# A change to a kernel

A Trainium2 kernel in raw Bass. Each change is traced through the code before it is run; then its result is given, and at the end why.

## The inputs

The reference program's inputs, by name, type and shape:

~~~text
L0_attn_a_x: float32 [2, 512, 256]
L0_attn_a_block_values: float32 [128, 64, 64, 16]
L0_attn_a_cols: int32 [128]
L0_attn_a_rows: int32 [128]
L0_attn_b_Wq: float32 [2048, 256]
L0_attn_b_Wk: float32 [512, 256]
L0_attn_b_Wv: float32 [512, 256]
L0_attn_b_Wo: float32 [256, 2048]
L0_attn_b_q_scale: float32 [128]
L0_attn_b_k_scale: float32 [128]
L0_ffn_gate_w: float32 [16, 256]
L0_ffn_w13: float32 [16, 352, 256]
L0_ffn_w2: float32 [16, 256, 176]
L0_ffn_sw13: float32 [704, 256]
L0_ffn_sw2: float32 [256, 352]
~~~

## The kernel

This version passes the check below. Parts that the changes do not touch are left out, as marked.

~~~python
from contextlib import ExitStack
import concourse.bass as bass
from concourse import mybir
F32 = mybir.dt.float32
F32R = mybir.dt.float32r
BF16 = mybir.dt.bfloat16
I32 = mybir.dt.int32
ALU = mybir.AluOpType
ACT = mybir.ActivationFunctionType
AX_X = mybir.AxisListType.X
P = 128
B, C, D = 2, 512, 256
NT = B * C // P
GC = C // P
KH = D // P
# ... lines 16 to 31 left out
NU = B * REP
NQ = C // P
# ... lines 34 to 116 left out
def conv_phase(nc, cm, pm, ps, ins, following, prefetch, first_weights):
    with ExitStack() as ctx:
# ... lines 119 to 430 left out
        def tensor(t):
# ... lines 432 to 450 left out
            def products(st, c, r, half=None, last=False, apart=False):
                w, tap = pair_index(c, 2 * r), st * 2
                batch = slice(0, B) if half is None else slice(half, half + 1)
# ... lines 454 to 544 left out
def attention_weights(cm, pm):
# ... lines 546 to 549 left out
    s = {n: cm(f"qkv_{n}") for n in ("w_in", "wq_hi_done", "wq_lo_done", "wkv_hi_done", "wkv_lo_done")}
    def views(raw):
        both = raw[:].rearrange("p (k f) -> p k f", k=KH)
# ... lines 553 to 555 left out
    def round_q(a, raw):
# ... lines 557 to 563 left out
    return dict(parts=(q_hi, q_lo, kv_hi, kv_lo), s=s, round_kv=round_kv, round_q=round_q, low_kv=low_kv, low_q=low_q)
def ffn_phase(nc, cm, pm, ps, ins, tag, factors, turn_banks, unfinished, prefetched, following, qkv, first_weights, ended, closing, out):
    with ExitStack() as ctx:
        sb = lambda n, s, d: ctx.enter_context(nc.sbuf_tensor(f"{tag}_{n}", s, d))
        xt_hi, xt_lo, xt_hi_done, xt_done, ln = layernorm_engines(tag, factors, [ps[i] for i in turn_banks], 0 if unfinished["turned"] else 2, unfinished["added"],
                                                               ctx, nc, cm, pm, ps)
        WC = KH * 2 * P
        wraw = [sb(f"wraw{i}", [P, WC + D], F32) for i in range(2)]
# ... lines 572 to 582 left out
        qkv_raw = sb("qkv_raw", [P, KH * (REP + 2) * HD], F32) if qkv is not None else None
# ... lines 584 to 600 left out
        w_in = [cm(f"{tag}_w_in{i}") for i in range(2)]
        X = pm["X"]
        pg, pu, py = ps[0:4:2], ps[1:4:2], ps[4:8]
# ... lines 604 to 609 left out
        def sync(sp):
            def load(m, slot, w13, w2, rows):
                sp.dma_start(wraw[slot][:, 0:KH * 2 * rows], w13).then_inc(w_in[slot], 16)
                sp.dma_start(wraw[slot][0:rows, WC:WC + D], w2).then_inc(w_in[slot], 16)
# ... lines 614 to 619 left out
            if qkv is not None:
                sp.dma_start(qkv_raw[:], ins["wqkv"][0]).then_inc(qkv["s"]["w_in"], 16)
# ... lines 622 to 630 left out
            if out is not None:
# ... lines 632 to 649 left out
        def columns(part):
            return (slice(0, HALF), 0) if part is None else (slice(part * HALF // 2, (part + 1) * HALF // 2), part)
        def raw_views(m, slot, rows):
            if isinstance(m, int) and m == 0:
                return pm["first_w"][:, 0:FIRST_W2], pm["first_w"][0:rows, FIRST_W2:FIRST_W2 + D]
            return wraw[slot][:, 0:KH * 2 * rows], wraw[slot][0:rows, WC:WC + D]
        def scalar(a):
            def round_w13(m, slot, use, rows, reuse):
                if use is not None:
                    a.wait_ge(w_in[slot], 32 * (use - (slot == 0)))
# ... lines 660 to 705 left out
            ln["scalar"](a, (0,))
            ln["scalar"](a, (1,))
# ... lines 708 to 725 left out
            if qkv is not None:
                a.wait_ge(qkv["s"]["w_in"], 16)
                qkv["round_q"](a, qkv_raw)
            round_h(n + 1, 1, 3, P, True)
            silu(n + 2, 0, P, True)
            if qkv is not None:
                qkv["round_kv"](a, qkv_raw)
# ... lines 733 to 737 left out
            if qkv is not None:
                a.activation(table[:], pm["ones"][:], ACT.Exp)
        def gpsimd(g):
# ... lines 741 to 756 left out
            def scale_set(n, half, st, part=None):
# ... lines 758 to 760 left out
                if part is None:
# ... lines 762 to 792 left out
            if following is not None:
                qkv["low_q"](g, qkv_raw, 0)
            scale_set(n + 2, 0, 1)
            if following is not None:
                qkv["low_kv"](g, qkv_raw, 0)
            for part in range(2):
                scale_set(n + 3, 1, 1, part)
            if following is not None:
# ... lines 801 to 817 left out
        def vector(v):
            unfinished["finish"](v, ln["low_half"])
            ln["low_half"](v, 1)
# ... lines 821 to 907 left out
            if following is not None:
# ... lines 909 to 916 left out
            if following is not None:
# ... lines 918 to 921 left out
        def tensor(t):
# ... lines 923 to 936 left out
            def gate_up(n, half, m, slot, rows, reuse):
# ... lines 938 to 954 left out
                for gu, q, out_rows, w, x in products:
                    if isinstance(n, int) and n == 0 and gu == 0 and q == 2 * KH + (KH - 1) * unfinished["turned"]:
                        ln["tensor"](t, 1)
# ... lines 958 to 999 left out
            if not unfinished["turned"]:
                ln["tensor"](t, 0)
# ... lines 1002 to 1047 left out
def attention_phase(nc, cm, pm, ps, ins, factors, unfinished, qkv, following, prefetch, first_weights, ended):
    with ExitStack() as ctx:
        sb = lambda n, s, d: ctx.enter_context(nc.sbuf_tensor(f"at_{n}", s, d))
        xt_hi, xt_lo, xt_hi_done, xt_done, ln = layernorm_engines("at", factors, [ps[i] for i in (4, 6, 5, 7)], 3, unfinished["added"], ctx, nc, cm, pm,
                                                               ps)
        GW = (REP + 2) * HD
        wraw = sb("wraw", [P, KH * GW], F32)
        wq_hi, wq_lo, wkv_hi, wkv_lo = qkv["parts"]
# ... lines 1056 to 1073 left out
        s = {n: cm(f"at_{n}") for n in (
            "scale_in", "scale_ready", "o_in", "acc_free", "wo_hi_done", "wo_lo_done", "kv_ready", "ksum_done", "ksum_eps_done", "krs_done", "kn_done", "kt_ready",
            "kt_hi_done", "kt_lo_done", "v_hi_done", "v_lo_done", "q_ready", "q_rows_done", "qsq_done", "qt_ready",
            "qt_hi_done", "qt_lo_done", "qk_eps_ready", "qrs_done", "s_ready", "max_done", "bias_done", "exp_done", "rec_done",
            "prob_done", "pt_ready", "pt_hi_done", "pt_lo_done", "o_ready", "ot_hi_done", "ot_lo_done", "y_ready")}
        s.update(qkv["s"])
        X = pm["X"]
        S_BANK = ((0, 0), (0, P), (1, 0), (2, 0))
        AHEAD = NQ + 1
        HALVES = [HD >> i for i in range(1, HD.bit_length())]
        QSQ_STEPS = 2 + len(HALVES)
        Q_BANK, T_BANK, O_BANK = 3, 4, 7
        Y_BANKS = {False: (4, 5, 6, 7), True: (3, 0, 6, 7)}
        KV_BANK = (0, 1, 2, 3)
        FIRST_KV_BANK, FIRST_KT_BANK, FIRST_Q_BANK = (0, 1, 4, 5), (2, 7), (3, 2, 6, 3)
        T_CUTS = (0, TOFF[1], TOFF[2], TOFF[4])
        def opening(g):
            return isinstance(g, int) and g == 0
        def kv_bank(g, q):
            return ps[FIRST_KV_BANK[q] if opening(g) else KV_BANK[q]]
        def kt_bank(g, b):
            return ps[FIRST_KT_BANK[b] if opening(g) else b]
        def tile_at(k):
            n = AHEAD + k
            return n, n // NQ % B, n % NQ
        def has_tile(k, last):
            return k < NU and not (last and k + AHEAD >= B * NQ)
        def steps_of(k):
            return (k if k < NU else None, k - 1 if 1 <= k <= NU else None, k - 2 if 2 <= k <= NU else None,
                    k + 1 if k + 1 < NU else None)
        def sync(sp):
            ended(sp)
            sp.dma_start(scales[:, 0:1], ins["q_scale"].rearrange("(d a) -> d a", a=1)).then_inc(s["scale_in"], 16)
            sp.dma_start(scales[:, 1:2], ins["k_scale"].rearrange("(d a) -> d a", a=1)).then_inc(s["scale_in"], 16)
            sp.dma_start(oraw[:], ins["wo"][0]).then_inc(s["o_in"], 16)
            prefetch[0](sp)
            with sp.Fori(1, NKV) as g:
                sp.wait_ge(s["wkv_lo_done"], g)
                sp.wait_ge(s["wq_lo_done"], g)
                sp.dma_start(wraw[:], ins["wqkv"][bass.ds(g, 1)].rearrange("a p f -> (a p) f")).then_inc(s["w_in"], 16)
                sp.wait_ge(s["wo_lo_done"], g * 2)
                sp.dma_start(oraw[:], ins["wo"][bass.ds(g, 1)].rearrange("a p f -> (a p) f")).then_inc(s["o_in"], 16)
        def scalar(a):
            def round_kv_weights(g):
                a.wait_ge(s["w_in"], g * 16 + 16)
                qkv["round_kv"](a, wraw)
            def square_keys(g, banks):
                for q in banks:
                    a.wait_ge(s["kv_ready"], g * 4 + (q + 1))
                    kv = kv_bank(g, q)[:].rearrange("p (t f) -> p t f", t=2)
                    for j in range(2):
                        tt = 2 * q + j
                        a.activation(ksq[:, tt, :], kv[:, j, 0:HD], ACT.Square, accum_out=ksum[:, tt:tt + 1])\
                         .then_inc(s["ksum_done"], 1)
            def round_values(g, banks=range(4)):
                for q in banks:
                    kv = kv_bank(g, q)[:].rearrange("p (t f) -> p t f", t=2)
                    a.activation(v_hi[:, 2 * q:2 * q + 2, :], kv[:, :, HD:2 * HD], ACT.Copy).then_inc(s["v_hi_done"], 1)
            def copy_rows(g, n, b, j, bank=Q_BANK):
                a.wait_ge(s["q_ready"], g * B * NQ + (n + 1))
                a.activation(q_rows[:, b, j, :], ps[bank][:], ACT.Copy).then_inc(s["q_rows_done"], 1)
            def query(g, u):
                a.wait_ge(s["qt_ready"], g * NU + (u + 1))
                a.activation(qt_hi[:, u % 2, :], ps[Q_BANK][:], ACT.Copy).then_inc(s["qt_hi_done"], 1)
            def round_keys(g, b):
                a.wait_ge(s["kt_ready"], g * B + (b + 1))
                a.activation(kt_hi[:, b, :], kt_bank(g, b)[:], ACT.Copy, scale=kq_scale[:, 0:1]).then_inc(s["kt_hi_done"], 1)
            def open_group(g):
                for b in range(B):
                    round_keys(g, b)
                query(g, 0)
            def output(g, u):
                a.wait_ge(s["o_ready"], g * NU + (u + 1))
                a.activation(ot_hi[:, u, :], ps[O_BANK][:], ACT.Copy).then_inc(s["ot_hi_done"], 1)
# ... lines 1148 to 1158 stand in the diff
                            n = P * (j + 1)
                            a.activation(prob[:, sl, POFF[j]:POFF[j + 1]], ps[bank][:, col:col + n], ACT.Exp,
                                         bias=sbias[:, sl, j:j + 1],
                                         scale=qrs[:, score // REP, score % REP, j:j + 1],
# ... lines 1163 to 1170 stand in the diff
                        output(g, value)
                    if turn is not None:
                        for c in range(3):
                            a.wait_ge(s["pt_ready"], g * 3 * NU + (3 * turn + c + 1))
                            n = T_CUTS[c + 1] - T_CUTS[c]
                            a.activation(pt_hi[:, turn % 2, T_CUTS[c]:T_CUTS[c + 1]], ps[T_BANK + c][:, 0:n], ACT.Copy)\
                             .then_inc(s["pt_hi_done"], 1)
                    if k == 1:
                        a.wait_ge(s["o_in"], g * 16 + 16)
                        a.wait_ge(s["acc_free"], g * 4 + 4)
                        a.activation(wo_hi[:].rearrange("p h d -> p (h d)"), oraw[:], ACT.Copy)\
# ... lines 1182 to 1191 stand in the diff
                    square_keys(g + 1, (2, 3))
                else:
                    first_weights["round"](a)
                output(g, NU - 1)
                if not last:
                    round_values(g + 1)
                    open_group(g + 1)
                    group_steps(g + 1, (0,), False)
            ln["scalar"](a, (0,))
# ... lines 1201 to 1210 stand in the diff
            copy_rows(0, NQ, 1, 0)
            square_keys(0, (2, 3))
            round_values(0, (2, 3))
            group_steps(0, (0,), False)
            with a.Fori(0, NKV - 1) as g:
                group(g, False)
            group(NKV - 1, True)
            a.activation(pm["spare"][:], ones[:], ACT.Silu)
        def gpsimd(p):
            def key_factors(g, batches=range(B)):
                for b in batches:
                    part = slice(b * NQ, (b + 1) * NQ)
                    p.wait_ge(s["ksum_eps_done"], g * B + (b + 1))
                    p.tensor_tensor(krs[:, part], ksum_eps[:, part], pm["minus_half"][:, part], ALU.pow)\
                     .then_inc(s["krs_done"], 1)
            def query_factors(g, n, b, j):
                n = g * B * NQ + n
                p.wait_ge(s["q_rows_done"], n + 1)
                if not isinstance(n, int) or n >= 1:
                    p.wait_ge(s["qrs_done"], n)
                rows = q_rows[:, b, j, :].rearrange("p (h d) -> p h d", h=REP)
                p.tensor_tensor(qsq[:], rows, rows, ALU.mult).then_inc(s["qsq_done"], 1)
                for i, width in enumerate(HALVES):
                    p.wait_ge(s["qsq_done"], n * QSQ_STEPS + (i + 1))
                    p.tensor_tensor(qsq[:, :, 0:width], qsq[:, :, 0:width], qsq[:, :, width:2 * width], ALU.add)\
                     .then_inc(s["qsq_done"], 1)
                p.wait_ge(s["qsq_done"], n * QSQ_STEPS + QSQ_STEPS - 1)
                p.tensor_tensor(qsq[:, :, 0], qsq[:, :, 0], qk_eps[:], ALU.add).then_inc(s["qsq_done"], 1)
                p.wait_ge(s["qsq_done"], (n + 1) * QSQ_STEPS)
                p.tensor_tensor(qrs[:, b, :, j], qsq[:, :, 0], pm["minus_half"][:, 0:REP], ALU.pow)\
                 .then_inc(s["qrs_done"], 1)
            def behind_probabilities(g, u):
                p.wait_ge(s["prob_done"], g * NU * NQ + NQ * (u + 1))
            def low_output_weights(g, part):
                p.wait_ge(s["wo_hi_done"], g + 1)
                heads = slice(part * REP // 2, (part + 1) * REP // 2)
                cols = slice(heads.start * D, heads.stop * D)
                p.tensor_tensor(wo_lo[:, heads, :].rearrange("p h d -> p (h d)"), oraw[:, cols],
                                wo_hi[:, heads, :].rearrange("p h d -> p (h d)").bitcast(F32), ALU.subtract)\
                 .then_inc(s["wo_lo_done"], 1)
            def steps(g, ks, last):
                for k in ks:
                    if k in (3, 4):
                        behind_probabilities(g, k - 1)
                        low_output_weights(g, k - 3)
                    if has_tile(k, last):
                        query_factors(g, *tile_at(k))
                    if k == 2 and not last:
                        qkv["low_q"](p, wraw, g + 1)
                    if k == 5 and not last:
                        behind_probabilities(g, k - 1)
                        qkv["low_kv"](p, wraw, g + 1)
            def group(g, last):
                steps(g, range(2, NU), last)
                if not last:
                    key_factors(g + 1)
                    steps(g + 1, range(2), False)
            factors["powers"](p, 1)
            key_factors(0, (0,))
            p.memset(qk_eps[:], HD * QK_EPS).then_inc(s["qk_eps_ready"], 1)
            p.wait_ge(s["qk_eps_ready"], 1)
            for j in range(NQ):
                query_factors(0, j, 0, j)
            key_factors(0, (1,))
            query_factors(0, NQ, 1, 0)
# ... lines 1276 to 1282 left out
        def add_output(v, g, q, last=False):
# ... lines 1284 to 1293 left out
        def vector(v):
# ... lines 1295 to 1299 left out
            def normal_keys(g, b):
                v.wait_ge(s["krs_done"], g * B + (b + 1))
                for tt in range(b * NQ, (b + 1) * NQ):
                    if tt % 2 == 0:
                        v.wait_ge(s["v_hi_done"], g * 4 + (tt // 2 + 1))
                    kv = kv_bank(g, tt // 2)[:].rearrange("p (t f) -> p t f", t=2)
                    v.tensor_scalar(kn[:, tt, :], kv[:, tt % 2, 0:HD], krs[:, tt:tt + 1], None, ALU.mult)\
                     .then_inc(s["kn_done"], 1)
            def values_low(g, b):
                for q in (2 * b, 2 * b + 1):
                    kv = kv_bank(g, q)[:].rearrange("p (t f) -> p t f", t=2)
                    v.tensor_tensor(v_lo[:, 2 * q:2 * q + 2, :], kv[:, :, HD:2 * HD],
                                    v_hi[:, 2 * q:2 * q + 2, :].bitcast(F32), ALU.subtract)\
                     .then_inc(s["v_lo_done"], 1)
            def keys_and_values(g):
                for b in range(B):
                    normal_keys(g, b)
                    values_low(g, b)
            def query_low(g, u):
                v.wait_ge(s["qt_hi_done"], g * NU + (u + 1))
                v.tensor_tensor(qt_lo[:, u % 2, :], ps[Q_BANK][:], qt_hi[:, u % 2, :].bitcast(F32), ALU.subtract)\
                 .then_inc(s["qt_lo_done"], 1)
            def keys_low(g, b):
                v.wait_ge(s["kt_hi_done"], g * B + (b + 1))
                v.scalar_tensor_tensor(out=kt_lo[:, b, :], in0=kt_bank(g, b)[:], scalar=kq_scale[:, 0:1],
                                       in1=kt_hi[:, b, :].bitcast(F32), op0=ALU.mult, op1=ALU.subtract)\
                 .then_inc(s["kt_lo_done"], 1)
            def open_group(g):
                for b in range(B):
                    keys_low(g, b)
                query_low(g, 0)
            def output_low(g, u):
                v.wait_ge(s["ot_hi_done"], g * NU + (u + 1))
                v.tensor_tensor(ot_lo[:, u, :], ps[O_BANK][:], ot_hi[:, u, :].bitcast(F32),
                                ALU.subtract).then_inc(s["ot_lo_done"], 1)
            def transposed_low(g, u, cuts):
                for c in cuts:
                    v.wait_ge(s["pt_hi_done"], g * 3 * NU + (3 * u + c + 1))
                    n = T_CUTS[c + 1] - T_CUTS[c]
                    dst = slice(T_CUTS[c], T_CUTS[c + 1])
                    v.tensor_tensor(pt_lo[:, u % 2, dst], ps[T_BANK + c][:, 0:n],
                                    pt_hi[:, u % 2, dst].bitcast(F32), ALU.subtract)\
                     .then_inc(s["pt_lo_done"], 1)
            def maxima(g, u, tiles):
                sl = u % 2
                for j in tiles:
                    bank, col = S_BANK[j]
                    v.wait_ge(s["s_ready"], g * NU * NQ + (NQ * u + (NQ if j < 2 else NQ - j)))
                    v.tensor_reduce(smax[:, sl, j:j + 1], ps[bank][:, col:col + P * (j + 1)], AX_X, ALU.max)\
                     .then_inc(s["max_done"], 1)
                v.wait_ge(s["qrs_done"], g * NU + NQ * (u // REP + 1))
                v.wait_ge(s["max_done"], g * NU * NQ + (NQ * u + NQ - j))
                v.scalar_tensor_tensor(out=sbias[:, sl, j:j + 2], in0=smax[:, sl, j:j + 2], scalar=-1.0,
                                       in1=qrs[:, u // REP, u % REP, j:j + 2], op0=ALU.mult, op1=ALU.mult)\
                 .then_inc(s["bias_done"], 1)
            def probabilities(g, u, tiles=range(NQ)):
                sl = u % 2
                if 0 in tiles:
                    v.wait_ge(s["exp_done"], g * NU * NQ + NQ * (u + 1))
                    v.reciprocal(rrec[:, sl, :], rsum[:, sl, :]).then_inc(s["rec_done"], 1)
                    v.wait_ge(s["rec_done"], g * NU + (u + 1))
                for j in tiles:
                    pj = prob[:, sl, POFF[j]:POFF[j + 1]]
                    v.tensor_scalar(pj, pj, rrec[:, sl, j:j + 1], None, ALU.mult).then_inc(s["prob_done"], 1)
            def group_steps(g, ks, pending):
                for k in ks:
# ... lines 1366 to 1371 stand in the diff
                        maxima(g, score, (3, 2))
                    if first:
                        normal_keys(g, 1)
                    if k == 1:
                        probabilities(g, 0, (2, 3))
                    if value is not None:
                        transposed_low(g, value, (1,))
                    if score is not None:
                        maxima(g, score, (1, 0))
                    if value is not None:
                        transposed_low(g, value, (2,))
                    if first:
                        values_low(g, 1)
                    if second:
# ... lines 1386 to 1399 stand in the diff
                group_steps(g, range(2, NU + 1), False)
                if not last:
                    key_sums(g + 1, 0)
                transposed_low(g, NU - 1, (0, 1, 2))
                if not last:
                    key_sums(g + 1, 1)
                output_low(g, NU - 1)
                if not last:
                    keys_and_values(g + 1)
                for q in range(2):
                    add_output(v, g, q, last)
                if not last:
                    open_group(g + 1)
                if last:
                    v.wait_ge(s["acc_free"], g * 4 + 6)
                    following["statistics"](v, range(HT))
                    following["variances"](v, 0)
                add_output(v, g, 2, last)
                if not last:
                    group_steps(g + 1, (0, 1), True)
                else:
                    v.wait_ge(s["acc_free"], g * 4 + 7)
                    following["statistics"](v, range(HT, NT - 2))
                    following["variances"](v, 1)
                    following["normalize"](v, 0)
                    following["normalize"](v, 1)
            unfinished["finish"](v, ln["low_half"])
            v.wait_ge(s["scale_in"], 32)
# ... lines 1428 to 1435 stand in the diff
            key_sums(0, 1)
            group_steps(0, (0, 1), False)
            with v.Fori(0, NKV - 1) as g:
                v.wait_ge(s["acc_free"], g * 4 + 4)
                group(g, False)
            v.wait_ge(s["acc_free"], 4 * NKV)
            group(NKV - 1, True)
        def tensor(t):
            def triple(dst, lhs, rhs, start, stop, in_opened_bank=False):
                (lh, ll), (rh, rl) = lhs, rhs
                for q, (l, r) in enumerate(((lh, rh), (ll, rh), (lh, rl))):
                    m = t.matmul(dst, l, r, start=start and q == 0, stop=stop and q == 2,
                                 skip_group_check=in_opened_bank)
                return m
            def keys_and_values(g, banks):
                for q in banks:
                    for j in range(2):
                        tok = slice((2 * q + j) * P, (2 * q + j + 1) * P)
                        for k in range(KH):
                            m = triple(kv_bank(g, q)[:, j * 2 * HD:(j + 1) * 2 * HD],
                                       (xt_hi[:, k, tok], xt_lo[:, k, tok]),
                                       (wkv_hi[:, k, :], wkv_lo[:, k, :]), k == 0, k == KH - 1)
                    m.then_inc(s["kv_ready"], 1)
            def first_keys_and_values(banks, ready, between=None):
                def products(q, k, pairs, first, last):
                    steps = [(j, x, w) for j in range(2) for x, w in pairs]
                    for n, (j, x, w) in enumerate(steps):
                        tok = slice((2 * q + j) * P, (2 * q + j + 1) * P)
                        m = t.matmul(kv_bank(0, q)[:, j * 2 * HD:(j + 1) * 2 * HD], x[:, k, tok], w[:, k, :],
                                     start=first and n == 0, stop=last and n == len(steps) - 1,
                                     skip_group_check=True)
                    return m
                for k in range(KH):
                    t.wait_ge(xt_hi_done, ready + k + 1)
                    for q in banks:
                        products(q, k, ((xt_hi, wkv_hi), (xt_hi, wkv_lo)), k == 0, False)
                if between is not None:
                    between()
                for k in range(KH):
                    t.wait_ge(xt_done, ready + k + 1)
                    for q in banks:
                        m = products(q, k, ((xt_lo, wkv_hi),), False, k == KH - 1)
                        if k == KH - 1:
                            m.then_inc(s["kv_ready"], 1)
            def first_rows(tiles, low):
                for j in tiles:
                    tok = slice(j * P, (j + 1) * P)
                    steps = [(k, xt_lo, wq_hi) for k in range(KH)] if low else \
                            [(k, xt_hi, w) for k in range(KH) for w in (wq_hi, wq_lo)]
                    for n, (k, x, w) in enumerate(steps):
                        m = t.matmul(ps[FIRST_Q_BANK[j]][:], x[:, k, tok], w[:, k, :], start=not low and n == 0,
                                     stop=low and n == len(steps) - 1, skip_group_check=True)
                    if low:
                        m.then_inc(s["q_ready"], 1)
            def query_rows(b, j, bank=Q_BANK):
                tok = slice(b * C + j * P, b * C + (j + 1) * P)
                for k in range(KH):
                    m = triple(ps[bank][:], (xt_hi[:, k, tok], xt_lo[:, k, tok]),
                               (wq_hi[:, k, :], wq_lo[:, k, :]), k == 0, k == KH - 1)
                m.then_inc(s["q_ready"], 1)
            def rows_ahead(g, k):
                n, b, j = tile_at(k)
                t.wait_ge(s["qt_lo_done"], g * NU + min(k + 2, NU))
                t.wait_ge(s["q_rows_done"], g * B * NQ + n)
                if n == B * NQ:
                    t.wait_ge(s["wq_lo_done"], g + 2)
                query_rows(b, j)
            def turn_query(g, u, ready=None, last=False):
                b, h = divmod(u, REP)
                if ready is None:
                    ready = min(AHEAD + u - 1, B * NQ) if last else AHEAD + u - 1
                t.wait_ge(s["q_rows_done"], g * B * NQ + ready)
                for j in range(NQ):
                    m = t.transpose(ps[Q_BANK][:, j * P:(j + 1) * P], q_rows[:, b, j, h * HD:(h + 1) * HD], pm["ident"][:])
                m.then_inc(s["qt_ready"], 1)
            def turn_keys(g, b):
                if opening(g):
                    t.wait_ge(s["kn_done"], NQ * (b + 1))
                else:
                    t.wait_ge(s["v_lo_done"], g * 4 + (2 + b))
                for j in range(NQ):
                    m = t.transpose(kt_bank(g, b)[:, j * P:(j + 1) * P], kn[:, b * NQ + j, :], pm["ident"][:])
                m.then_inc(s["kt_ready"], 1)
            def open_group(g):
                for b in range(B):
                    turn_keys(g, b)
                t.wait_ge(s["v_lo_done"], g * 4 + 4)
                turn_query(g, 0)
            def group_steps(g, ks, last, pending=False):
                def scores(u):
                    b, sl = u // REP, u % 2
                    def open_bank(dst, mask):
                        t.matmul(dst, pm["ident_b"][:], mask, start=True, stop=False, skip_group_check=True)
                    def diagonal(j):
                        bank, col = S_BANK[j]
                        return ps[bank][:, col + j * P:col + (j + 1) * P]
                    if u >= 1:
                        t.wait_ge(s["exp_done"], g * NU * NQ + (NQ * (u - 1) + 1))
                    open_bank(diagonal(3), pm["causal"][:])
                    t.wait_ge(s["qt_lo_done"], g * NU + (u + 1))
                    for j in reversed(range(NQ)):
                        bank, col = S_BANK[j]
                        if j == 2:
                            open_bank(diagonal(2), pm["causal"][:])
                            if u >= 1:
                                t.wait_ge(s["exp_done"], g * NU * NQ + NQ * u)
                            open_bank(ps[S_BANK[0][0]][:].rearrange("p (a c) -> p a c", a=2)[:, :, 0:P],
                                      pm["causal"][:].unsqueeze(1).to_broadcast([P, 2, P]))
                        q = slice(j * P, (j + 1) * P)
                        n = P * (j + 1)
                        triple(ps[bank][:, col:col + n], (qt_hi[:, sl, q], qt_lo[:, sl, q]),
                               (kt_hi[:, b, 0:n], kt_lo[:, b, 0:n]), False, True, True).then_inc(s["s_ready"], 1)
                def transposes(u):
                    sl = u % 2
                    t.wait_ge(s["prob_done"], g * NU * NQ + NQ * (u + 1))
                    for i in range(NQ):
                        bank = T_BANK + min(i, 2)
                        if u >= 1 and i < 3:
                            t.wait_ge(s["pt_lo_done"], g * 3 * NU + (3 * (u - 1) + i + 1))
                        base = TOFF[i] - T_CUTS[min(i, 2)]
                        for j in range(i, NQ):
                            c = base + (j - i) * P
                            p0 = POFF[j] + i * P
                            m = t.transpose(ps[bank][:, c:c + P], prob[:, sl, p0:p0 + P], pm["ident"][:])
                        if i != 2:
                            m.then_inc(s["pt_ready"], 1)
                def values(u):
                    b, sl = u // REP, u % 2
                    if u >= 1:
                        t.wait_ge(s["ot_lo_done"], g * NU + u)
                    for i in range(NQ):
                        if i < 3:
                            t.wait_ge(s["pt_lo_done"], g * 3 * NU + (3 * u + i + 1))
                        src = slice(TOFF[i], TOFF[i + 1])
                        m = triple(ps[O_BANK][:, i * P:C], (v_hi[:, b * NQ + i, :], v_lo[:, b * NQ + i, :]),
                                   (pt_hi[:, sl, src], pt_lo[:, sl, src]), i == 0, i == NQ - 1)
# ... lines 1572 to 1581 stand in the diff
                        turn_keys(g, 1)
                        keep_busy(t, pm, ps[T_BANK + 2], 2)
                    if k == NU - 1 and last:
                        t.wait_ge(s["wo_lo_done"], g * 2 + 2)
                        t.wait_ge(s["qt_lo_done"], g * NU + NU)
                    if k >= NU - 1 and last:
                        project(g, 0, last, (k - (NU - 1),))
                    if k == 1:
                        t.wait_ge(s["acc_free"], g * 4 + 3)
                        t.wait_ge(s["v_lo_done"], g * 4 + 4)
                    if k == 2:
                        t.wait_ge(s["acc_free"], g * 4 + 4)
                        t.wait_ge(s["kt_lo_done"], g * B + B)
                    if k == NU and not last:
                        t.wait_ge(s["exp_done"], g * NU * NQ + NU * NQ)
                        t.wait_ge(s["wkv_lo_done"], g + 2)
                        keys_and_values(g + 1, (0, 1, 2))
                    if value is not None:
# ... lines 1600 to 1607 stand in the diff
                        keys_and_values(g + 1, (3,))
                    else:
                        t.wait_ge(s["exp_done"], g * NU * NQ + NU * NQ)
                        project(g, 1, last, (0,))
                    values(NU - 1)
                    if last:
                        project(g, 1, last, (1,))
            def project(g, q, last=False, tiles=(0, 1)):
                b, j0 = divmod(2 * q, NQ)
                t.wait_ge(s["ot_lo_done"], g * NU + (REP * (b + 1)))
                for j in tiles:
                    tok = slice((j0 + j) * P, (j0 + j + 1) * P)
                    for h in range(REP):
                        m = triple(ps[Y_BANKS[last][q]][:, j * D:(j + 1) * D],
                                   (ot_hi[:, b * REP + h, tok], ot_lo[:, b * REP + h, tok]),
                                   (wo_hi[:, h, :], wo_lo[:, h, :]), h == 0, h == REP - 1)
                if 1 in tiles:
                    m.then_inc(s["y_ready"], 1)
            def group(g, last):
                group_steps(g, range(2, NU + 1), last)
                t.wait_ge(s["wo_lo_done"], g * 2 + 2)
                t.wait_ge(s["pt_lo_done"], g * 3 * NU + 3 * NU)
                if last:
                    project(g, 2, last)
                    project(g, 3, last)
                else:
                    project(g, 0)
                    project(g, 1)
                    open_group(g + 1)
                    project(g, 2)
                    t.wait_ge(s["kt_lo_done"], g * B + 2 * B)
                    group_steps(g + 1, (0, 1), False, pending=True)
            ln["tensor"](t, 0)
            t.wait_ge(s["wkv_lo_done"], 1)
# ... lines 1642 to 1655 stand in the diff
            t.wait_ge(s["v_lo_done"], 2)
            t.wait_ge(s["kt_lo_done"], 1)
            group_steps(0, (0, 1), False)
            with t.Fori(0, NKV - 1) as g:
                group(g, False)
            group(NKV - 1, True)
    def ended_attention(e):
        e.wait_ge(s["y_ready"], 4 * NKV)
    def added(t):
        t.wait_ge(s["acc_free"], 4 * NKV + 4)
    return dict(finish=last_output, added=added, turned=False), ended_attention, (sync, scalar, gpsimd, vector, tensor)
def build(nc, ins, out):
    with ExitStack() as ctx:
        cm = lambda n: ctx.enter_context(nc.semaphore(n))
        sb = lambda n, s, d: ctx.enter_context(nc.sbuf_tensor(n, s, d))
        ps = [ctx.enter_context(nc.psum_tensor(f"bank{i}", [P, 512], F32)) for i in range(8)]
        pm = {
            "X": sb("X", [P, NT, D], F32),
            "xn": sb("xn", [P, NT, D], F32),
            "ident": sb("ident", [P, P], F32),
            "ident_b": sb("ident_b", [P, P], BF16),
            "causal": sb("causal", [P, P], BF16),
            "zeros": sb("zeros", [P, B * D], BF16),
            "ones": sb("ones", [P, 1], F32),
            "stats": sb("stats", [P, NT, 6], F32),
            "moments": sb("moments", [P, NT, 2], F32),
            "var_eps": sb("var_eps", [P, NT], F32),
            "rstd": sb("rstd", [P, NT], F32),
            "first_w": sb("first_w", [P, FIRST_W2 + D], F32),
            "spare": sb("spare", [P, 1], F32),
            "first_hi": sb("first_hi", [P, FIRST_W2], F32R),
            "first_lo": sb("first_lo", [P, FIRST_W2], F32R),
            "minus_half": sb("minus_half", [P, B * NCB], F32),
            "held": sb("held", [P, 4 * KH * REP * HD], F32R),
        }
        qkv = attention_weights(cm, pm)
        natural = tuple(range(NT))
        lower_rows_first = tuple(b * GC + r for pair in ((2, 3), (0, 1)) for b in range(B) for r in pair)
        half = slice(0, HT)
        factors = [layernorm_factors(tag, cm, pm, order, parts) for tag, order, parts in (
            ("f1", lower_rows_first, (half, slice(HT, NT, 2), slice(HT + 1, HT + 2), slice(HT + 3, NT))),
            ("at", natural, (half, slice(HT, NT))),
            ("f2", natural, (half, slice(HT, NT - 2), slice(NT - 2, NT))))]
        first_in = cm("first_in")
        def first_ffn(sp):
            rows = SHARED[0]
            sp.dma_start(pm["first_w"][:, 0:FIRST_W2], ins["sw13_0"]).then_inc(first_in, 16)
            sp.dma_start(pm["first_w"][0:rows, FIRST_W2:FIRST_W2 + D], ins["sw2"][0:rows, :]).then_inc(first_in, 16)
        prefetch = [(first_ffn, lambda e: e.wait_ge(first_in, 32)),
                    (first_ffn, lambda e: e.wait_ge(first_in, 64))]
        first = [first_ffn_weights(tag, cm, pm, prefetch[i][1]) for i, tag in enumerate(("f1", "f2"))]
        rest, ended, conv = conv_phase(nc, cm, pm, ps, ins, factors[0], prefetch[0], first[0])
        rest, ended, ffn1 = ffn_phase(nc, cm, pm, ps, ins, "f1", factors[0], (6, 7, 4, 5), rest, prefetch[0],
                                      factors[1], qkv, first[0], ended, ((0, 2), (1, 3)), None)
        rest, ended, attention = attention_phase(nc, cm, pm, ps, ins, factors[1], rest, qkv, factors[2], prefetch[1],
                                                 first[1], ended)
        rest, ended, ffn2 = ffn_phase(nc, cm, pm, ps, ins, "f2", factors[2], (4, 5, 6, 7), rest, prefetch[1],
                                      None, None, first[1], ended, ((0, 1), (2, 3)), out)
        block = ctx.enter_context(nc.Block())
        @block.sync
        def _(sp):
            conv[0](sp)
            ffn1[0](sp)
            attention[0](sp)
            ffn2[0](sp)
# ... lines 1721 to 1786 left out
~~~

## The check

Each version is built for the chip and then run in the instruction-level simulator with its race detector on. The run must end, and the outputs must be finite and agree with the reference within bounds. A version can fail by a data race, a semaphore race, a deadlock, NaN or inf, wrong values, a read of memory that it has not written, or a refusal by the build. The simulator fills memory that was never written with NaN and refuses most reads of bytes that still belong to an earlier tile.

## Change 1, to the kernel above

~~~diff
--- before.py
+++ after.py
@@ -1148,11 +1148,11 @@
             def group_steps(g, ks, last):
                 for k in ks:
                     score, turn, value, ahead = steps_of(k)
+                    if ahead is not None:
+                        query(g, ahead)
                     if score is not None:
                         sl = score % 2
                         for j in reversed(range(NQ)):
-                            if k <= 1 and j == 1:
-                                query(g, ahead)
                             if j % 2:
                                 a.wait_ge(s["bias_done"], g * 2 * NU + (2 * score + (NQ - j + 1) // 2))
                             bank, col = S_BANK[j]
@@ -1163,8 +1163,11 @@
                                          accum_out=rsum[:, sl, j:j + 1]).then_inc(s["exp_done"], 1)
                     if opening(g) and k == 0:
                         round_keys(g, 1)
-                    if ahead is not None and k > 1:
-                        query(g, ahead)
+                    if has_tile(k, last):
+                        copy_rows(g, *tile_at(k))
+                    if k == 2 and not last:
+                        a.wait_ge(s["w_in"], g * 16 + 32)
+                        qkv["round_q"](a, wraw)
                     if k == NU and not last:
                         square_keys(g + 1, (0, 1))
                     if value is not None:
@@ -1182,10 +1185,6 @@
                          .then_inc(s["wo_hi_done"], 1)
                     if k == 2 and not last:
                         round_kv_weights(g + 1)
-                    if has_tile(k, last):
-                        copy_rows(g, *tile_at(k))
-                    if k == 2 and not last:
-                        qkv["round_q"](a, wraw)
             def group(g, last):
                 group_steps(g, range(1, NU + 1), last)
                 if not last:
@@ -1201,10 +1200,10 @@
             square_keys(0, (0, 1))
             for j in range(2):
                 copy_rows(0, j, 0, j, FIRST_Q_BANK[j])
-            ln["scalar"](a, (1,))
+            round_values(0, (0, 1))
             for j in range(2, NQ):
                 copy_rows(0, j, 0, j, FIRST_Q_BANK[j])
-            round_values(0, (0, 1))
+            ln["scalar"](a, (1,))
             query(0, 0)
             a.wait_ge(s["scale_ready"], 1)
             round_keys(0, 0)
@@ -1366,6 +1365,8 @@
                     score, turn, value, ahead = steps_of(k)
                     first = opening(g) and k == 0
                     second = opening(g) and k == 1
+                    if ahead is not None:
+                        query_low(g, ahead)
                     if value is not None:
                         transposed_low(g, value, (0,))
                     if score is not None:
@@ -1386,14 +1387,10 @@
                         keys_low(g, 1)
                     if pending and k == 1:
                         add_output(v, g - 1, 3)
-                    if k <= 1:
-                        query_low(g, ahead)
                     if k == 0:
                         probabilities(g, 0, (0, 1))
                     elif score is not None:
                         probabilities(g, score)
-                    if ahead is not None and k > 1:
-                        query_low(g, ahead)
                     if value is not None:
                         output_low(g, value)
             def group(g, last):
@@ -1428,8 +1425,8 @@
             v.tensor_tensor(kq_scale[:], scales[:, 0:1], scales[:, 1:2], ALU.mult).then_inc(s["scale_ready"], 1)
             v.sem_inc(s["acc_free"], 4)
             key_sums(0, 0)
+            normal_keys(0, 0)
             ln["low_half"](v, 1)
-            normal_keys(0, 0)
             values_low(0, 0)
             query_low(0, 0)
             keys_low(0, 0)
@@ -1572,10 +1569,13 @@
                     m.then_inc(s["o_ready"], 1)
                 for k in ks:
                     score, turn, value, ahead = steps_of(k)
+                    if ahead is not None:
+                        t.wait_ge(s["qt_lo_done"], g * NU + (k + 1))
+                        turn_query(g, ahead, last=last)
                     if score is not None:
                         scores(score)
-                    if ahead is not None:
-                        turn_query(g, ahead, last=last)
+                    if has_tile(k, last):
+                        rows_ahead(g, k)
                     if pending:
                         project(g - 1, 3, tiles=(k,))
                     elif k == 0:
@@ -1600,8 +1600,6 @@
                         values(value)
                     if turn is not None:
                         transposes(turn)
-                    if has_tile(k, last):
-                        rows_ahead(g, k)
                 if NU in ks:
                     if not last:
                         t.wait_ge(s["q_rows_done"], g * B * NQ + (AHEAD + NU))
@@ -1642,14 +1640,13 @@
             t.wait_ge(s["wq_lo_done"], 1)
             first_keys_and_values((0, 1), 0, lambda: first_rows((0, 1), False))
             first_rows((0, 1), True)
-            ln["tensor"](t, 1)
             query_rows(0, 2, FIRST_Q_BANK[2])
             t.wait_ge(s["q_rows_done"], 1)
             query_rows(0, 3, FIRST_Q_BANK[3])
+            ln["tensor"](t, 1)
+            turn_query(0, 0, NQ)
+            turn_keys(0, 0)
             first_keys_and_values((2,), KH)
-            turn_query(0, 0, NQ)
-            t.wait_ge(s["q_rows_done"], 2)
-            turn_keys(0, 0)
             first_keys_and_values((3,), KH)
             t.wait_ge(s["qt_lo_done"], 1)
             query_rows(1, 0)
~~~

### Trace

1. Hunks in order.
 - Scalar steps: `query(g, ahead)` moves to the head of the step, and `copy_rows` and `round_q` move to just after the exponentials, with a new `w_in` wait. This touches bank 3, `qt_hi`, `q_rows`, `wraw`.
 - Scalar opening: `round_values(0, (0, 1))` now precedes `ln["scalar"](a, (1,))`.
 - Vector steps: `query_low(g, ahead)` moves to the head.
 - Vector opening: `normal_keys(0, 0)` precedes `ln["low_half"](v, 1)`.
 - Tensor steps: a new `qt_lo_done` wait and `turn_query` go first, and `rows_ahead` follows `scores`.
 - Tensor opening: `ln["tensor"](t, 1)`, `turn_query`, `turn_keys` are reordered and the wait `q_rows_done >= 2` is removed.

2. Sizes. A q bank is 512 wide and four HD blocks fill a kv bank, so HD=128, REP=4, NU=8, AHEAD=5, KH=2. Query u uses slot u%2.

3. Does the early `query(k+1)` overwrite weights that `scores(k-1)` still reads? At k=2 it writes slot 1, last read by `scores(1)`. It waits for `qt_ready`, incremented by `turn_query(3)`, behind `scores(1)` on the tensor queue. The Trainium skill's TensorE page gives program-order completion for matmuls. Vector's `qt_lo` write waits on `qt_hi_done`, hence behind the same point.

4. Is bank 3 free for each writer?
 - k=0: `turn_query(1)` waits for `qt_lo_done` 1 and `q_rows_done` 5. `rows_ahead(0)` waits for `qt_lo_done` 2 and rows 5.
 - k=3: the turn waits for `qt_lo_done` 4 and rows 8. Tile 8 waits for 5 and 8.
 - k=7, not last: no turn; tile 12 waits for min(9,8)=8 and rows 12.
 - Last group, k=4: no new rows, ready=min(9,8)=8, and the added wait of 5 protects query 4's low read.
 Every access to this bank is covered.

5. Can the new order deadlock? In step k, tensor's turn needs only copies and low parts of step k-1. Scalar's first act is `query(k+1)`, vector's first is its low part, and that releases `rows_ahead(k)`. Scalar's copy then waits for `q_ready`, issued before `values` and `transposes`. In opening k=0, scalar waits for `kt_ready` 2 before copying tile 5; tensor reaches `turn_keys(g, 1)` without needing that copy. Vector supplies `kn_done` 8 after scores 3 and 2. No cycle here.

6. Pending boundary. Vector does `open_group(g+1)` and `add_output(v, g, 2, last)` before step 0; tensor issues project 2 before it. At k=1, scalar's `acc_free >= g*4+4` comes from vector's `add_output(v, g - 1, 3)`, fed by project 3 tile 1. Tensor reaches that after `rows_ahead(1)`, which needs `qt_lo_done` 3 from vector's step head and tile 5's copy from scalar step 0. It proceeds.

7. Are q weights overwritten early? For g=0, k=2, `copy_rows` of tile 7 waits for `q_ready` 8, so tensor has finished the old weights before `round_q`. The new wait is 32: 16 from the FFN-phase load plus 16 from loop trip 1. It equals `round_kv_weights(1)`'s value. Tile 8 waits for `wq_lo_done` 2, produced by GpSimd after tile 7's factors; those need rows 8, already copied.

8. `q_rows` and `qrs` reuse. Tile 8 at k=3 replaces row (0,0); its last turn was query 3, in step 2. GpSimd replaces `qrs` for batch 0 only after `q_rows_done` 9, behind scalar's exponentials for score 3. Tile 12 at k=7 replaces batch 1's row 0 after query 7 turned in step 6. Scalar is strict FIFO, as the PSUM page states.

9. Opening order. Scalar squares kv banks 0 and 1, copies rows 0 and 1, then rounds values. The `kv_ready` waits in `square_keys` cover the rounding. Vector's `normal_keys(0, 0)` needs `krs_done` 1 and `v_hi_done` 1 and 2, none dependent on `ln["low_half"](v, 1)`. `key_sums(0, 0)` already preceded it. Scalar reaches `ln["scalar"]` after rows 2 and 3; tensor issues those rows first.

10. Does removing `q_rows_done >= 2` expose bank 2? It held row 1. `turn_query(0, 0, NQ)` waits for 4 earlier on the same queue, so it closes.

11. Could `ln["tensor"](t, 1)` overwrite row 2 in bank 6 or row 3 in bank 3? Its body is left out. In the passing version both row writes directly followed it without a wait for its readers, so it cannot own 6 or 3; from list (4,6,5,7), with two banks per half, 5 and 7 remain. Kv bank 5 is written after `first_keys_and_values((2,), KH)` has waited for `xt_done` 4. Key bank 7 comes later still.

12. Slot reuse in `prob`, `sbias`, `rsum` hangs on `s_ready` of `scores(k)`, behind `transposes(k-2)` and `exp_done` of k-1. It is unaffected. Allocations of `kn` and `v_hi` are left out; no printed line aliases them with `xn`.

13. Forecast: a pass. The riskiest access is the earlier overwrite of bank 3 by `turn_query`, closed by `t.wait_ge(s["qt_lo_done"], g * NU + (k + 1))` with the row-copy wait inside `turn_query`. Residual risk lies in the hidden layernorm code.

Verdict before the run: it passes the check (chance of passing: 86 in 100).

### Result

The version failed with a data race.

~~~text
PsumBankConflict: PSUM bank conflict (core 0): PE WRITE(bank1) and the earlier Activation READ(bank1) both use PSUM bank 1, partitions 0-31, and nothing orders them: the earlier instruction is Activation instruction #344 and engine PE is only synchronized with Activation instructions through #343.
Prior Instruction I-864 : ACT Activation out=[dt.float32@at_prob_set+384:[[2560, 128], [1, 384]], dt.float32@at_rsum_set+2:[[8, 128], [1, 1]]] in=[dt.float32@bank1_set:[[512, 128], [1, 384]], dt.float32@at_sbias_set+2:[[8, 128], [1, 1]], dt.float32@at_qrs_set+26:[[32, 128], [1, 1]], 0] func=ActivationFunctionType.Exp  update:S[at_exp_done]++1
Current Instruction I-7826 :  PE Matmult out=[dt.float32@bank1_set+256:[[512, 128], [1, 128]]] in=[dt.bfloat16@causal_set:[[128, 128], [1, 128]], dt.bfloat16@ident_b_set:[[128, 128], [1, 128]]] start_tensor_calc=True stop_tensor_calc=False tile_size=(128, 128) tile_position=(0, 0) 
~~~

## Trying a fix

The message sets a PE write of bank 1, columns 256 to 383 (`open_bank(diagonal(2), ...)`), against an earlier Activation read, #344: an `Exp` for j=2, with `rsum` offset 2. Its `qrs` offset 26 is 16+8+2, hence score 6, so the writer is `scores(7)`. #343 is j=3, covered by the wait for `NQ * (u - 1) + 1`. Before the change, `query(g, 7)` followed the exponentials of step 6, so `qt_lo_done` also covered j=2. Moving the query to the step head removed that. In earlier steps `turn_query`'s wait for the previous row copy hides the gap; at k=7 there is no turn, and in the last group that wait stops growing after k=3. A count of two before bank 1 opens is needed; bank 0 already waits for four.

~~~diff
--- before.py
+++ after.py
@@ -1534,4 +1534,6 @@
                         bank, col = S_BANK[j]
                         if j == 2:
+                            if u >= 1:
+                                t.wait_ge(s["exp_done"], g * NU * NQ + (NQ * (u - 1) + 2))
                             open_bank(diagonal(2), pm["causal"][:])
                             if u >= 1:
~~~

Exponentials run j=3, 2, 1, 0, so the second count is bank 1's reader; its bias also follows both maxima of that pair. Now each of banks 2, 1 and 0 has its own wait, in every group. No cycle arises: those exponentials belong to score u-1 and need nothing from `scores(u)`. The early `query` and `turn_query` stay. Left over is a second hidden fault in the last group or at the handover to the next phase. Chance of passing: 85 in 100.

The patched version passed the check.

The run confirms that waiting for the second exponential before bank 1 opens removes the conflict and that no further fault shows, the last group included; the patched version was not run on a chip. The patch cures the fault. It gives up only the unsafe overlap of that opening with the j=2 read, and the early queries stay. Raising the count before `diagonal(3)` to two would also serve, but would order bank 2's opening after a read of bank 1 that it does not touch.

## Why change 1 failed

A bank may be opened again only once its last reader is known to have finished, through a wait that counts that reader or through a chain of waits that is ordered after it. In `scores(u)` the exponential wait before `diagonal(2)` counts one, and bank 1's reader is the second. Before the change the `qt_lo_done` wait carried the rest: scalar's query ran behind that reader, and `query_low` behind the query.

A chip can be harmed: the mask write may destroy scores not yet read, and the Trainium skill's page "PSUM — Partial Sum Buffer" says unordered access to one bank and quadrant can raise `PSUM_COLLISION`.

The trace in hindsight. Step 12 came nearest. Its claim about `prob`, `sbias` and `rsum` holds, because those slots were last used for step k-2. It named "`exp_done` of k-1" without noting that the wait before `diagonal(3)` counts only the first exp of that step, and it did not ask the same question of the PSUM score banks. Among the PSUM banks of the repeated steps, steps 1 and 4 followed bank 3 alone; no step followed banks 0, 1 and 2 in their use for scores. Step 13 is false: it forecast a pass and placed the residual risk in the hidden layernorm code, while the fault lay in printed code, and the patched version passed with a wait added there.

The printed code was enough. Asking what `t.wait_ge(s["qt_lo_done"], g * NU + (u + 1))` had implied would have exposed the loss. Step 4 even noted "k=7, not last: no turn" without seeing that this removes the remaining row-copy ordering for `scores(7)`. The bank 3 counts in step 4 recount correctly.

To carry over. When a producer moves earlier in its engine's queue, take each wait on its semaphore, and on semaphores that other engines raise behind it, and list which earlier reads and writes on that queue it used to cover; check every PSUM bank or buffer used behind it, including steps where another wait disappears because its guard is None or no longer helps because its count stops growing.
